# A change to a kernel

A Trainium2 kernel in raw Bass. Each change is traced through the code before it is run; then its result is given, and at the end why.

## The inputs

The reference program's inputs, by name, type and shape:

~~~text
x: float32 [32, 256, 512]
ctx_512: float32 [32, 256, 256]
L0_xattn_Wq: float32 [512, 512]
L0_xattn_bq: float32 [512]
L0_xattn_Wk: float32 [256, 512]
L0_xattn_bk: float32 [512]
L0_xattn_Wv: float32 [256, 512]
L0_xattn_bv: float32 [512]
L0_xattn_gamma: float32 [512]
L0_xattn_beta: float32 [512]
L1_xattn_Wq: float32 [512, 512]
L1_xattn_bq: float32 [512]
L1_xattn_Wk: float32 [256, 512]
L1_xattn_bk: float32 [512]
L1_xattn_Wv: float32 [256, 512]
L1_xattn_bv: float32 [512]
L1_xattn_Wo: float32 [512, 512]
L1_xattn_bo: float32 [512]
~~~

## The kernel

This version passes the check below. Parts that the changes do not touch are left out, as marked.

~~~python
from contextlib import ExitStack
import concourse.bass as bass
from concourse import mybir
F32 = mybir.dt.float32
F32R = mybir.dt.float32r
ALU = mybir.AluOpType
ACT = mybir.ActivationFunctionType
AX_X = mybir.AxisListType.X
P = 128
BANKS = 8
LOWEST = -3.4028235e38
EPS = 1e-6
FRONT = {"xT", "cT", "rb", "y", "s0", "rs", "wc", "pr"}
# ... lines 14 to 31 stand in the diff
    bank.update(zip(PREP0 + PREP1A + PREP1B + PREP1C, PREP_BANKS))
    return bank
BANK = place_banks()
def front_only(order):
    return [t for t in order if t[0] in FRONT]
def insert_after(order, tile, extra):
    at = order.index(tile) + 1
    return order[:at] + extra + order[at:]
# ... lines 40 to 52 stand in the diff
        n = 16 * (self.known // 2 + 1)
        return n if self.j is None else self.j * 16 + n
    def fill(self, tile):
        b = BANK[tile]
        def upto(order, end):
# ... lines 58 to 66 stand in the diff
    M, C = ctx.shape[1:]
    PAIRS = S // 2
    KD, KC = D // P, C // P
    J = 2 * T // P
    RT, RM = T // P, M // P
    SCALE = float(D) ** -0.5
    assert (T, M, D, C) == (256, 256, 512, 256) and wq0.shape == (D, D)
    x_rows = x.rearrange("s t d -> (s t) d")
    ctx_rows = ctx.rearrange("s m c -> (s m) c")
    out_rows = out.rearrange("s t d -> (s t) d")
    with ExitStack() as whole:
        def sb(name, shape, dt=F32, scope=whole):
            return scope.enter_context(nc.sbuf_tensor(name, shape, dt))
        def pair(name, shape, scope=whole):
            return sb(name + "_hi", shape, F32R, scope), sb(name + "_lo", shape, F32R, scope)
        def sem(name):
            return whole.enter_context(nc.semaphore(name))
        psum = [whole.enter_context(nc.psum_tensor(f"bank{b}", [P, 512], F32)) for b in range(BANKS)]
        ident = sb("ident", [P, P])
        ones_r = sb("ones_r", [P, P], F32R)
        WQK = [pair("wqk0", [P, KD, C]), pair("wqk1", [P, KD, C])]
        WV0 = pair("wv0", [P, KC, D])
        WVO = pair("wvo", [P, KC, D])
# ... lines 90 to 92 left out
        bv0_b = sb("bv0_b", [P, D])
        gamma_b = sb("gamma_b", [P, D])
        beta_b = sb("beta_b", [P, D])
        gamma_col, bv1_col = sb("gamma_col", [P, KD]), sb("bv1_col", [P, KD])
        gscale = sb("gscale", [P, KD])
        XN = [sb("x_even", [P, J, D]), sb("x_odd", [P, J, D])]
        ctxn = sb("ctxn", [P, J, C])
        XT = pair("xT", [P, KD, J * P])
        Y = pair("y", [P, KC, J * P])
        E0 = sb("e0", [P, 2, RM, T])
        N = sb("n", [P, J, D])
# ... lines 104 to 113 stand in the diff
        mv = sb("mv", [P, J, 2])
        var_eps = sb("var_eps", [P, J])
        rstd = sb("rstd", [P, J])
        waited = sb("waited", [P, 2])
        minus_half = sb("minus_half", [P, J])
        CT_even, CN_even = pair("cT_even", [P, KC, J * P]), pair("cn_even", [P, J, C])
        with ExitStack() as stage0:
            wq0_sb = sb("wq0_sb", [P, KD, D], scope=stage0)
            wk0_sb = sb("wk0_sb", [P, KC, D], scope=stage0)
            wv0_sb = sb("wv0_sb", [P, KC, D], scope=stage0)
            wqT0 = sb("wqT0", [P, KD, D], scope=stage0)
            wkT0 = sb("wkT0", [P, KD, C], scope=stage0)
        CT_odd, CN_odd = pair("cT_odd", [P, KC, J * P]), pair("cn_odd", [P, J, C])
        W = pair("w", [P, 2, RM, T])
        WC = pair("wc", [P, 2, KC, T])
        CT, CN = [CT_even, CT_odd], [CN_even, CN_odd]
        with ExitStack() as stage1:
            wq1_sb = sb("wq1_sb", [P, KD, D], scope=stage1)
# ... lines 132 to 136 left out
            wo1_sb = sb("wo1_sb", [P, KD, D], scope=stage1)
# ... lines 138 to 140 left out
            bq1_b = sb("bq1_b", [P, D], scope=stage1)
            bk1_b = sb("bk1_b", [P, D], scope=stage1)
# ... lines 143 to 145 left out
        Y1 = pair("y1", [P, KC, J * P])
        PT = pair("pt", [P, 2, RM, T])
        PC = pair("pc", [P, 2, KC, T])
        E1 = sb("e1", [P, 2, RT, M])
        R = sb("r", [P, J, D])
        filled = [sem(f"filled{b}") for b in range(BANKS)]
# ... lines 152 to 157 stand in the diff
        loaded = {n: sem(f"{n}_loaded") for n in
                  ("wk0", "wv0", "rows0", "rows1", "cols", "wq1", "wk1", "wv1", "wo1")}
# ... lines 160 to 169 stand in the diff
        stats_ready, mv_ready = sem("stats_ready"), sem("mv_ready")
        var_ready, rstd_ready, n_ready = sem("var_ready"), sem("rstd_ready"), sem("n_ready")
        prod_ready, r1_ready = sem("prod_ready"), sem("r1_ready")
        mx1_ready, top1_ready, neg1_ready, rinv1_ready = (sem("mx1_ready"), sem("top1_ready"),
                                                          sem("neg1_ready"), sem("rinv1_ready"))
        scaled_ready, resid_ready = sem("scaled_ready"), sem("resid_ready")
        block = whole.enter_context(nc.Block())
        def at(tile):
            return psum[BANK[tile]]
        def wait_filled(eng, it, name, k=0):
# ... lines 180 to 185 stand in the diff
                iteration(Iteration(PAIRS, 1, j))
                iteration(Iteration(PAIRS, 2, j))
            iteration(Iteration(PAIRS, PAIRS - 1))
            iteration(Iteration(PAIRS, PAIRS))
        @block.sync
        def _(sp):
            def known_early(it, value):
                if it.j is not None:
                    sp.compute_val(value)
                return value
            def rows_of(t, start):
                return t[bass.ds(start, J * P), :].rearrange("(j p) d -> p j d", p=P)
            def by_partition(v):
                return v.rearrange("(k p) -> p k", p=P)
            for k in range(KD):
                sp.dma_start(wq0_sb[:, k, :], wq0[k * P:(k + 1) * P, :]).then_inc(wq0_loaded[k], 16)
            sp.dma_start(wk0_sb[:], wk0.rearrange("(k p) e -> p k e", p=P)).then_inc(loaded["wk0"], 16)
            for t, v in ((bq0_b, bq0), (bk0_b, bk0)):
                sp.dma_start(t[:], v.partition_broadcast(P)).then_inc(loaded["rows0"], 16)
            sp.dma_start(XN[0][:], rows_of(x_rows, 0)).then_inc(x_loaded[0], 16)
            sp.dma_start(ctxn[:], rows_of(ctx_rows, 0)).then_inc(ctx_loaded, 16)
            sp.dma_start(wv0_sb[:], wv0.rearrange("(k p) e -> p k e", p=P)).then_inc(loaded["wv0"], 16)
            for t, v in ((bv0_b, bv0), (gamma_b, gamma), (beta_b, beta), (bo1_b, bo1)):
                sp.dma_start(t[:], v.partition_broadcast(P)).then_inc(rows_in_or_stored, 16)
            sp.dma_start(wq1_sb[:], wq1.rearrange("(k p) e -> p k e", p=P)).then_inc(loaded["wq1"], 16)
            for t, v in ((bq1_b, bq1), (bk1_b, bk1)):
                sp.dma_start(t[:], v.partition_broadcast(P)).then_inc(loaded["rows1"], 16)
            with nc.allow_non_contiguous_dma("two vectors, one element per partition"):
                for t, v in ((gamma_col, gamma), (bv1_col, bv1)):
                    sp.dma_start(t[:], by_partition(v)).then_inc(loaded["cols"], 16)
            sp.dma_start(wk1_sb[:], wk1.rearrange("(k p) e -> p k e", p=P)).then_inc(loaded["wk1"], 16)
            sp.dma_start(wv1_sb[:], wv1.rearrange("(k p) e -> p k e", p=P)).then_inc(loaded["wv1"], 16)
            sp.dma_start(wo1_sb[:], wo1.rearrange("(k p) e -> p k e", p=P)).then_inc(loaded["wo1"], 16)
            def iteration(it):
                more = it.j is not None or it.known < PAIRS - 1
                if more:
# ... lines 222 to 228 stand in the diff
                if more:
                    if it.back:
                        sp.wait_ge(n_ready, n_made)
                    sp.dma_start(XN[1 - it.parity][:], rows_of(x_rows, upcoming))\
                        .then_inc(x_loaded[1 - it.parity], 16)
# ... lines 234 to 245 stand in the diff
                n = it.fill((name, k))
                if it.j is not None or n > 1:
                    pe.wait_ge(emptied[BANK[name, k]], n - 1)
                return at((name, k))
            def end(mm, name, k=0):
                mm.then_inc(filled[BANK[name, k]], 1)
            def passes(w, m):
                return ((w[0], m[0]), (w[0], m[1]), (w[1], m[0]))
            def product(dst, terms, last=True, first=True):
                for n, (w, m) in enumerate(terms):
                    mm = pe.matmul(dst, w, m, start=first and n == 0, stop=last and n == len(terms) - 1)
                return mm
            def transposes(it, name, k, blocks):
                dst = begin(it, name, k)
# ... lines 260 to 262 left out
            def weight_products(it, L, wqT, wkT):
                for k in range(KD):
                    g, h = divmod(k, 2)
                    if h == 0:
                        dst = begin(it, f"wqk{L}", g)
                    for e in range(KD):
# ... lines 269 to 271 left out
                        mm = pe.matmul(dst[:, h * C:(h + 1) * C], wqT[:, e, k * P:(k + 1) * P], wkT[:, e, :],
                                       start=e == 0, stop=e == KD - 1)
                    if h == 1:
                        end(mm, f"wqk{L}", g)
            def spread(it, name, columns):
                transposes(it, name, 0, [columns[:, k:k + 1].to_broadcast([P, P]) for k in range(KD)])
            def transpose_kv(it, name, w, arrived):
                pe.wait_ge(arrived, 16)
                for g in range(2):
# ... lines 281 to 287 stand in the diff
                for k in range(KD):
                    pe.wait_ge(wq0_loaded[k], 16)
                    for e in range(KD):
                        mm = pe.transpose(at(("wqT0", e))[:, k * P:(k + 1) * P], wq0_sb[:, k, e * P:(e + 1) * P],
                                          ident[:])
                        if k == KD - 1:
                            end(mm, "wqT0", e)
                transpose_kv(it, "wkT0", wk0_sb, loaded["wk0"])
                weight_products(it, 0, wqT0, wkT0)
                pe.wait_ge(u_ready, 1)
                spread(it, "u0", terms[0])
            def prepare1a(it):
                pe.wait_ge(loaded["wq1"], 16)
                for e in range(KD):
                    transposes(it, "wqT1", e, [wq1_sb[:, k, e * P:(e + 1) * P] for k in range(KD)])
                transpose_kv(it, "wkT1", wk1_sb, loaded["wk1"])
            def prepare1b(it):
                transpose_kv(it, "wvT1", wv1_sb, loaded["wv1"])
                weight_products(it, 1, wqT1, wkT1)
                pe.wait_ge(dots_ready, (KD + KC + 1) + KD)
                spread(it, "q1", betaq)
# ... lines 309 to 325 stand in the diff
                for k in range(KD):
                    transposes(it, "xT", k, [xn[:, j, k * P:(k + 1) * P] for j in range(J)])
                pe.wait_ge(ctx_loaded, it.times(16, 16))
                for c in range(KC):
                    transposes(it, "cT", c, [ctxn[:, j, c * P:(c + 1) * P] for j in range(J)])
            def transpose_n(it):
                pe.wait_ge(n_ready, it.times(J, 0))
                for k in range(KD):
                    transposes(it, "nT", k, [N[:, j, k * P:(k + 1) * P] for j in range(J)])
            def project(it, name, source, wqk, src):
                dst = [begin(it, name, c) for c in range(KC)]
                for k in range(KD):
                    wait_emptied(pe, it, source, k)
                    for c in range(KC):
                        w = [h[:, k, c * P:(c + 1) * P] for h in wqk]
                        mm = product(dst[c][:], passes(w, [h[:, k, :] for h in src]),
                                     first=k == 0, last=k == KD - 1)
                        if k == KD - 1:
                            end(mm, name, c)
            def spread_r0(it):
                pe.wait_ge(r0s_ready, it.times(1, 1))
                spread(it, "rb", r0s)
            def scores0(it):
# ... lines 349 to 353 left out
                for b in range(2):
                    dst = begin(it, "s0", b)
# ... lines 356 to 364 left out
            def scores1(it):
                ct = CT[1 - it.parity]
                for c in range(KC):
                    wait_emptied(pe, it, "y1", c)
                for b in range(2):
                    dst = begin(it, "s1", b)
                    for tt in range(RT):
# ... lines 372 to 376 left out
                        mm = product(dst[:, tt * M:(tt + 1) * M], terms)
                    end(mm, "s1", b)
            def weigh(it, name, b, cn, probs):
                dst = begin(it, name, b)
                for ct in range(KC):
                    terms = []
                    for mt in range(RM):
                        terms += passes([h[:, b * RM + mt, ct * P:(ct + 1) * P] for h in cn],
                                        [h[:, b, mt, :] for h in probs])
# ... lines 386 to 405 stand in the diff
                    terms += passes([h[:, b, ct, tt * P:(tt + 1) * P] for h in left], [h[:, ct, :] for h in right])
                end(product(dst[:], terms), name, j)
            def iteration(it):
                begin_it = it.j is None and it.known == 0
                if begin_it:
                    prepare0(it)
                if it.front:
# ... lines 413 to 416 left out
                if it.back:
                    transpose_n(it)
                if it.front:
                    spread_r0(it)
                    scores0(it)
                if begin_it:
# ... lines 423 to 453 stand in the diff
        @block.scalar
        def _(act):
            def round_bank(it, name, k, dst, bias=None, scale=None):
                wait_filled(act, it, name, k)
                if bias is not None:
                    i = act.activation(dst, at((name, k))[:], ACT.Identity, bias=bias)
                elif scale is not None:
                    i = act.activation(dst, at((name, k))[:], ACT.Copy, scale=scale)
                else:
                    i = act.activation(dst, at((name, k))[:], ACT.Copy)
                i.then_inc(hi[name] if name in hi else prep_hi, 1)
            def prep_copy(it, name, k, dst, scale=1.0):
                wait_filled(act, it, name, k)
                src = at((name, k))[:, 0:dst.free_size()] if len(dst.shape) == 2 else at((name, k))[:]
                act.activation(dst, src, ACT.Copy, scale=scale).then_inc(emptied[BANK[name, k]], 1)
            def two(t, g):
                return t[:, 2 * g:2 * g + 2, :].rearrange("p k c -> p (k c)")
            def round_weights(it, L, k, scale):
                g, h = divmod(k, 2)
                wait_filled(act, it, f"wqk{L}", g)
                act.activation(WQK[L][0][:, k, :], at((f"wqk{L}", g))[:, h * C:(h + 1) * C], ACT.Copy,
                               scale=scale).then_inc(prep_hi, 1)
# ... lines 476 to 493 left out
            def cut_v0(it):
                act.wait_ge(loaded["wv0"], 16)
                act.activation(WV0[0][:], wv0_sb[:], ACT.Copy).then_inc(wv0_hi, 1)
            def prepare1c(it):
                prep_copy(it, "u1", 0, u_b[1][:])
                for c in range(KC):
                    round_bank(it, "wvo", c, WVO[0][:, c, :])
            def softmax0(it):
                for b in range(2):
                    act.wait_ge(neg0_ready, it.times(2, b + 1))
                    for mt in range(RM):
                        q = b * RM + mt
                        e = act.activation(E0[:, b, mt, :], E0[:, b, mt, :], ACT.Exp,
                                           bias=neg0[:, q:q + 1], accum_out=sum0[:, q:q + 1])
                    e.then_inc(exp0_ready, 1)
                for b in range(2):
                    act.wait_ge(rinv0_ready, it.times(2, b + 1))
                    for mt in range(RM):
                        q = b * RM + mt
                        act.activation(W[0][:, b, mt, :], E0[:, b, mt, :], ACT.Copy,
                                       scale=rinv0[:, q:q + 1]).then_inc(hi["w"], 1)
            def softmax1(it):
                for b in range(2):
                    act.wait_ge(neg1_ready, it.times(2, b - 1))
                    for tt in range(RT):
                        q = b * RT + tt
                        e = act.activation(E1[:, b, tt, :], at(("s1", b))[:, tt * M:(tt + 1) * M], ACT.Exp,
                                           bias=neg1[:, q:q + 1], accum_out=sum1[:, q:q + 1])
# ... lines 522 to 528 stand in the diff
                    act.activation(prod[j % 2][:], prod[j % 2][:], ACT.Copy,
                                   accum_out=r1[:, j:j + 1]).then_inc(r1_ready, 1)
            def halves(t, b):
                return t[:, b].rearrange("p k t -> p (k t)")
            def iteration(it):
                begin_it = it.j is None and it.known == 0
                if begin_it:
                    prepare0(it)
                if it.front:
# ... lines 538 to 541 left out
                    act.wait_ge(ctx_loaded, it.times(16, 16))
                    act.activation(CN[it.parity][0][:], ctxn[:], ACT.Copy).then_inc(hi["cn"], 1)
# ... lines 544 to 564 left out
                if it.front:
                    if begin_it:
                        act.wait_ge(rows_in_or_stored, 16 * ROWS)
# ... lines 568 to 583 left out
        def _(dve):
            rounded = {"prep": 0, "dots": 0}
            def low(it, name, k, dst, high, bias=None, scale=None, per=0, back=0):
                dve.wait_ge(hi[name], it.times(per, k + 1 - back * per))
# ... lines 588 to 592 left out
                i.then_inc(emptied[BANK[name, k]], 1)
            def low_weights(it, name, k, parts, bank_parts, scales):
                rounded["prep"] += len(parts)
                dve.wait_ge(prep_hi, rounded["prep"])
                for (high, lo), src, scale in zip(parts, bank_parts, scales):
                    i = dve.scalar_tensor_tensor(lo, src, scale, high.bitcast(F32), ALU.mult, ALU.subtract)
                i.then_inc(emptied[BANK[name, k]], 1)
            def low_wqk(it, L, scale_of):
                for g in range(KD // 2):
                    bank = at((f"wqk{L}", g))
# ... lines 603 to 617 left out
            def wk_bq(L, wk, bq, bk):
# ... lines 619 to 622 left out
                dve.tensor_scalar(ccol[L], dots[L][:, KD:], SCALE, None, ALU.mult).then_inc(c_ready, 1)
            def prepare0(it):
                for e in (1, 3):
                    wait_filled(dve, it, "wqT0", e)
                    dve.tensor_copy(wqT0[:, e, :], at(("wqT0", e))[:]).then_inc(emptied[BANK["wqT0", e]], 1)
                wait_filled(dve, it, "wkT0", 1)
                dve.tensor_copy(wkT0[:, 2:4, :].rearrange("p k c -> p (k c)"), at(("wkT0", 1))[:])\
                   .then_inc(emptied[BANK["wkT0", 1]], 1)
                dve.wait_ge(loaded["rows0"], 16 * 2)
                dve.wait_ge(loaded["wk0"], 16)
# ... lines 633 to 637 left out
                dve.tensor_scalar(terms[0][:, :KD], dots[0][:, :KD], SCALE, None, ALU.mult).then_inc(u_ready, 1)
                low_wqk(it, 0, lambda k: SCALE)
            def prepare1a(it):
                dve.wait_ge(loaded["cols"], 16 * 2)
                dve.tensor_scalar(gscale[:], gamma_col[:], SCALE, None, ALU.mult).then_inc(gscale_ready, 1)
            def cut_v0(it):
                dve.wait_ge(wv0_hi, 1)
                dve.tensor_tensor(WV0[1][:], wv0_sb[:], WV0[0][:].bitcast(F32), ALU.subtract).then_inc(wv0_ready, 1)
            def row_terms1(it):
                dve.wait_ge(loaded["wq1"], 16)
                dve.wait_ge(loaded["rows1"], 16 * 2)
# ... lines 649 to 651 left out
                dve.tensor_tensor(terms[1][:, :KD], dots[1][:, :KD], gscale[:], ALU.mult).then_inc(u_ready, 1)
            def beta_wq1(it):
                dve.wait_ge(rows_in_or_stored, 16 * ROWS)
                for e in range(KD):
                    wait_emptied(dve, it, "wqT1", e)
                    dot(betaq[:, e:e + 1], wqT1[:, e, :], beta_b[:])
                dots_done()
            def prepare1b(it):
                low_wqk(it, 1, lambda k: gscale[:, k:k + 1])
                wait_filled(dve, it, "q1")
                dve.tensor_tensor(bq1_b[:], at(("q1", 0))[:], bq1_b[:], ALU.add).then_inc(emptied[BANK["q1", 0]], 1)
            def column_terms1(it):
# ... lines 664 to 678 stand in the diff
                    wait_emptied(dve, it, "u0")
                for j in range(J):
                    if it.j is not None or it.known or j:
                        dve.wait_ge(r0_ready, it.times(J, j))
                    dve.tensor_tensor_reduce(RB[:], XN[it.parity][:, j, :], u_b[0][:], 1.0, 0.0, ALU.mult,
                                             ALU.add, r0[:, j:j + 1]).then_inc(r0_ready, 1)
                dve.wait_ge(r0_ready, it.times(J, J))
                dve.tensor_scalar(r0s[:], r0[:], ccol[0][:, KC:KC + 1], None, ALU.add).then_inc(r0s_ready, 1)
            def maxima0(it):
                for b in range(2):
                    if b == 0:
                        wait_emptied(dve, it, "rb")
                    wait_filled(dve, it, "s0", b)
                    dve.memset(waited[:, b:b + 1], 0.0)
                    for mt in range(RM):
# ... lines 694 to 697 left out
                        i.then_inc(*((emptied[BANK["s0", b]], 1) if mt == RM - 1 else (mx0_ready, 1)))
                    dve.wait_ge(mx0_ready, it.times(2, b + 1))
                    wait_emptied(dve, it, "s0", b)
                    q = slice(b * RM, (b + 1) * RM)
                    dve.tensor_scalar(neg0[:, q], mx0[:, q], -1.0, None, ALU.mult).then_inc(neg0_ready, 1)
            def maxima1(it):
                s = ccol[1][:, KC:KC + 1]
                dve.wait_ge(r1_ready, it.times(J, 0))
                for b in range(2):
                    wait_filled(dve, it, "s1", b)
                    q = slice(b * RT, (b + 1) * RT)
                    dve.tensor_reduce(mx1[:, q], at(("s1", b))[:].rearrange("p (t m) -> p t m", t=RT), AX_X,
                                      ALU.max).then_inc(mx1_ready, 1)
                    dve.wait_ge(mx1_ready, it.times(2, b - 1))
                    dve.scalar_tensor_tensor(top1[:, q], r1[:, q], s, mx1[:, q], ALU.add, ALU.add)\
                       .then_inc(top1_ready, 1)
                    dve.wait_ge(top1_ready, it.times(2, b - 1))
                    dve.scalar_tensor_tensor(neg1[:, q], r1[:, q], s, top1[:, q], ALU.add, ALU.subtract)\
                       .then_inc(neg1_ready, 1)
            def normalise0(it):
                for b in range(2):
                    dve.wait_ge(exp0_ready, it.times(2, b + 1))
                    q = slice(b * RM, (b + 1) * RM)
                    dve.reciprocal(rinv0[:, q], sum0[:, q]).then_inc(rinv0_ready, 1)
                for b in range(2):
                    for mt in range(RM):
                        q = b * RM + mt
                        dve.wait_ge(hi["w"], it.times(2 * RM, q + 1))
# ... lines 726 to 731 stand in the diff
                    wait_filled(dve, it, "pr", j)
                    dve.wait_ge(x_biased, it.times(J, j + 1))
                    dve.tensor_tensor(xn[:, j, :], at(("pr", j))[:], xn[:, j, :], ALU.add)\
                       .then_inc(emptied[BANK["pr", j]], 1)
                def statistics(j):
                    wait_emptied(dve, it, "pr", j)
                    dve.bn_stats(stats[:, j, :], xn[:, j, :]).then_inc(stats_ready, 1)
                def aggregate(b):
                    for j in range(b * RT, (b + 1) * RT):
                        dve.bn_aggr(mv[:, j, :], stats[:, j, :]).then_inc(mv_ready, 1)
                    dve.wait_ge(mv_ready, it.times(J, (b + 1) * RT))
                    q = slice(b * RT, (b + 1) * RT)
                    dve.tensor_scalar(var_eps[:, q], mv[:, q, 1], EPS, None, ALU.add).then_inc(var_ready, 1)
                def normalise(j):
# ... lines 746 to 756 stand in the diff
                    low(it, "pt", b, halves(PT[1], b), halves(PT[0], b), per=2, back=1)
                if it.front:
                    add(0)
                    statistics(0)
                    add(1)
                if it.back:
                    cut_pt(0)
                    cut_pt(1)
                if it.front:
# ... lines 766 to 771 stand in the diff
                    add(2)
                    aggregate(0)
                    statistics(2)
                if it.back:
                    cut_pc(0)
                if it.front:
                    if it.back:
                        wait_filled(dve, it, "nT", KD - 1)
                        dve.wait_ge(scaled_ready, it.times(J, 0))
                    normalise(0)
# ... lines 782 to 805 stand in the diff
                begin_it = it.j is None and it.known == 0
                if begin_it:
                    prepare0(it)
                if it.front:
                    for k in range(KD):
                        low(it, "xT", k, XT[1][:, k, :], XT[0][:, k, :], per=KD)
                    for c in range(KC):
                        low(it, "cT", c, CT[it.parity][1][:, c, :], CT[it.parity][0][:, c, :], per=KC)
# ... lines 814 to 831 left out
                if it.back:
                    for c in range(KC):
                        low(it, "y1", c, Y1[1][:, c, :], Y1[0][:, c, :], bias=ccol[1][:, c:c + 1], per=KC, back=1)
                if it.front:
                    wait_filled(dve, it, "rs")
                    for j in range(J):
                        q = slice(j * P, (j + 1) * P)
                        i = dve.tensor_tensor_reduce(halves(E0, 0)[:, q], at(("rs", 0))[:, q], ident[:], 1.0, 0.0, ALU.mult,
                                                     ALU.add, rs[:, j:j + 1])
                    i.then_inc(emptied[BANK["rs", 0]], 1)
                    for b in range(2):
# ... lines 843 to 848 stand in the diff
                if begin_it:
                    prepare1c(it)
            run(dve, iteration)
        @block.gpsimd
        def _(pool):
            pool.memset(ones_r[:].bitcast(F32), 1.0).then_inc(consts_ready, 1)
# ... lines 855 to 857 left out
                               pattern=[[-1, P]], channel_multiplier=1).then_inc(ident_ready, 1)
            pool.memset(minus_half[:], -0.5).then_inc(consts_ready, 1)
            pool.wait_ge(consts_ready, 2)
            def cut_ctx(it):
# ... lines 862 to 867 stand in the diff
                    q = slice(b * RT, (b + 1) * RT)
                    pool.tensor_tensor(rstd[:, q], var_eps[:, q], minus_half[:, q], ALU.pow).then_inc(rstd_ready, 1)
            def row_products(it, blocks):
                for j in blocks:
                    pool.wait_ge(n_ready, it.times(J, j + 1 - J))
# ... lines 873 to 891 stand in the diff
                if it.back:
                    row_products(it, (0, 1))
                    if it.front:
                        scale_n(it)
# ... lines 896 to 902 stand in the diff
                    add_beta(it, (2, 3))
                if it.front:
                    rstds(it)
            def guarded(it):
                if it.j is None and it.known == 0:
                    iteration(it)
                    wait_emptied(pool, it, "u1")
                    pool.wait_ge(beta_ready, 1)
# ... lines 911 to 931 left out
~~~

## The check

Each version is built for the chip and then run in the instruction-level simulator with its race detector on. The run must end, and the outputs must be finite and agree with the reference within bounds. A version can fail by a data race, a semaphore race, a deadlock, NaN or inf, wrong values, a read of memory that it has not written, or a refusal by the build. The simulator fills memory that was never written with NaN and refuses most reads of bytes that still belong to an earlier tile.

## Change 1, to the kernel above

~~~diff
--- before.py
+++ after.py
@@ -14,18 +14,18 @@
 def tiles(name, n):
     return [(name, k) for k in range(n)]
 STEADY = (tiles("xT", 4) + tiles("cT", 2) + tiles("y", 2) + tiles("nT", 4) + tiles("rb", 1) + tiles("s0", 2)
-          + tiles("y1", 2) + tiles("rs", 1) + tiles("wc", 2) + tiles("s1", 2) + tiles("pr", 2) + tiles("pt", 2)
+          + tiles("y1", 2) + [("wc", 0), ("rs", 0), ("wc", 1)] + tiles("s1", 2) + tiles("pr", 2) + tiles("pt", 2)
           + [("pr", 2), ("pc", 0), ("pr", 3), ("pc", 1)] + tiles("out", 4))
 PREP0 = tiles("wqT0", 4) + tiles("wkT0", 2) + tiles("wqk0", 2) + tiles("u0", 1)
 PREP1A = tiles("wqT1", 4) + tiles("wkT1", 2)
 PREP1B = tiles("wvT1", 2) + tiles("wqk1", 2) + tiles("q1", 1)
-PREP1C = tiles("u1", 1) + tiles("wvo", 2) + tiles("bo1", 1)
-PREP_BANKS = (7, 0, 1, 2, 3, 4, 5, 6, 7) + (0, 1, 2, 3, 4, 5) + (6, 7, 2, 3, 4) + (3, 6, 7, 4)
+PREP1C = tiles("u1", 1) + tiles("bo1", 1) + tiles("wvo", 2)
+PREP_BANKS = (7, 0, 1, 2, 3, 4, 5, 6, 7) + (0, 1, 2, 3, 4, 5) + (6, 7, 2, 3, 4) + (3, 4, 6, 7)
 def place_banks():
     bank, turn = {}, 0
     for t in STEADY:
         if t[0] in ("rb", "rs"):
-            bank[t] = (turn + (3 if t[0] == "rb" else 5)) % BANKS
+            bank[t] = (turn + (3 if t[0] == "rb" else 4)) % BANKS
         else:
             bank[t] = turn % BANKS
             turn += 1
@@ -40,13 +40,17 @@
 FIRST = insert_after(insert_after(insert_after(front_only(STEADY), ("y", 1), PREP1A), ("s0", 1), PREP1B),
                      ("pr", 3), PREP1C)
 FIRST = PREP0 + FIRST
-LAST = [t for t in STEADY if t[0] not in FRONT]
+LATE = ("late", 3)
+BANK[LATE] = 0
+BEFORE_LAST = [t for t in STEADY if t != ("out", 3)]
+LAST = insert_after([t for t in STEADY if t[0] not in FRONT], ("y1", 1), [LATE])
 class Iteration:
     def __init__(self, pairs, known, j=None):
         self.pairs, self.known, self.j = pairs, known, j
         self.front = j is not None or known < pairs
         self.back = j is not None or known > 0
         self.parity = known % 2
+        self.before_last, self.last = j is None and known == pairs - 1, j is None and known == pairs
     def times(self, per, plus):
         return self.known * per + plus if self.j is None else self.j * (2 * per) + (self.known * per + plus)
     def loads(self):
@@ -58,9 +62,11 @@
             return sum(1 for t in order[:end] if BANK[t] == b)
         if self.j is None and self.known == 0:
             return upto(FIRST, FIRST.index(tile) + 1)
-        order = LAST if self.j is None and self.known == self.pairs else STEADY
-        steady = upto(STEADY, len(STEADY))
-        return self.times(steady, upto(FIRST, len(FIRST)) - steady + upto(order, order.index(tile) + 1))
+        first, steady = upto(FIRST, len(FIRST)), upto(STEADY, len(STEADY))
+        if self.last:
+            before = first + (self.known - 2) * steady + upto(BEFORE_LAST, len(BEFORE_LAST))
+            return before + upto(LAST, LAST.index(tile) + 1)
+        return self.times(steady, first - steady + upto(STEADY, STEADY.index(tile) + 1))
 def two_cross_attentions(nc, x, ctx, wq0, bq0, wk0, bk0, wv0, bv0, gamma, beta,
                          wq1, bq1, wk1, bk1, wv1, bv1, wo1, bo1, out):
     S, T, D = x.shape
@@ -104,10 +110,11 @@
         rs = sb("rs", [P, J])
         prod = [sb("prod0", [P, D]), sb("prod1", [P, D])]
         bias2 = sb("bias2", [P, D])
+        w_lo_sum = Y[1][:, 0, :]
         r0 = sb("r0", [P, J])
         r0s = sb("r0s", [P, J])
         RB = sb("rb", [P, J * P])
-        bias = [prod[0], prod[1], bias2, RB]
+        bias = [prod[0][:], prod[1][:], bias2[:], RB[:]]
         mx0, neg0, sum0, rinv0 = (sb(n, [P, J]) for n in ("mx0", "neg0", "sum0", "rinv0"))
         r1, mx1, top1, neg1, sum1, rinv1 = (sb(n, [P, J]) for n in ("r1", "mx1", "top1", "neg1", "sum1", "rinv1"))
         stats = sb("stats", [P, J, 6])
@@ -152,6 +159,7 @@
         emptied = [sem(f"emptied{b}") for b in range(BANKS)]
         x_loaded = [sem("x_even_loaded"), sem("x_odd_loaded")]
         ctx_loaded = sem("ctx_loaded")
+        last_stored = sem("last_stored")
         ROWS = 4
         rows_in_or_stored = sem("rows_in_or_stored")
         wq0_loaded = [sem(f"wq0_block{k}_loaded") for k in range(KD)]
@@ -160,10 +168,10 @@
         ident_ready, consts_ready, zeroed = sem("ident_ready"), sem("consts_ready"), sem("zeroed")
         wv0_hi, wv0_ready, gscale_ready = sem("wv0_rounded"), sem("wv0_ready"), sem("gscale_ready")
         dots_ready, u_ready, c_ready = sem("dots_ready"), sem("u_ready"), sem("c_ready")
-        beta_ready = sem("beta_ready")
+        bvwo_ready, beta_ready = sem("bvwo_ready"), sem("beta_ready")
         prep_hi = sem("prep_hi")
         hi = {n: sem(f"{n}_hi_ready") for n in ("xT", "cT", "cn", "y", "w", "wc", "nT", "y1", "pt", "pc")}
-        cn_lo, w_lo = sem("cn_lo_ready"), sem("w_lo_ready")
+        cn_lo, w_lo, w_lo_added = sem("cn_lo_ready"), sem("w_lo_ready"), sem("w_lo_added")
         r0_ready, r0s_ready, exp0_ready = sem("r0_ready"), sem("r0s_ready"), sem("exp0_ready")
         mx0_ready, neg0_ready, rinv0_ready = sem("mx0_ready"), sem("neg0_ready"), sem("rinv0_ready")
         bias_ready, x_biased = sem("bias_ready"), sem("x_biased")
@@ -180,6 +188,9 @@
             eng.wait_ge(filled[BANK[name, k]], it.fill((name, k)))
         def wait_emptied(eng, it, name, k=0):
             eng.wait_ge(emptied[BANK[name, k]], it.fill((name, k)))
+        before_last = Iteration(PAIRS, PAIRS - 1)
+        def residual_of(it):
+            return XN[1 - before_last.parity] if it.last else R
         def run(eng, iteration):
             iteration(Iteration(PAIRS, 0))
             with eng.Fori(0, (PAIRS - 2) // 2) as j:
@@ -222,7 +233,7 @@
                     upcoming = known_early(it, it.times(J * P, J * P))
                     cT_filled = known_early(it, it.fill(("cT", KC - 1)))
                     cn_cut = known_early(it, it.times(1, 1))
-                if it.back:
+                if it.back and not it.last:
                     finished = known_early(it, it.times(J * P, -J * P))
                     n_made = known_early(it, it.times(J, 0))
                     out_made = [known_early(it, it.fill(("out", j))) for j in range(J)]
@@ -234,12 +245,22 @@
                     sp.wait_ge(filled[BANK["cT", KC - 1]], cT_filled)
                     sp.wait_ge(cn_lo, cn_cut)
                     sp.dma_start(ctxn[:], rows_of(ctx_rows, upcoming)).then_inc(ctx_loaded, 16)
-                if it.back:
+                if it.back and not it.before_last and not it.last:
                     for j in range(J):
                         sp.wait_ge(emptied[BANK["out", j]], out_made[j])
                     sp.dma_start(rows_of(out_rows, finished), R[:]).then_inc(rows_in_or_stored, 16)
+                if it.last:
+                    for j in range(J - 1):
+                        wait_emptied(sp, before_last, "out", j)
+                    wait_emptied(sp, it, *LATE)
+                    sp.dma_start(rows_of(out_rows, (PAIRS - 2) * J * P), R[:]).then_inc(rows_in_or_stored, 16)
+                    for j in range(J):
+                        wait_emptied(sp, it, "out", j)
+                        start = ((PAIRS - 1) * J + j) * P
+                        sp.dma_start(out_rows[start:start + P, :], residual_of(it)[:, j, :]).then_inc(last_stored, 16)
             run(sp, iteration)
-            sp.wait_ge(rows_in_or_stored, 16 * (ROWS + PAIRS))
+            sp.wait_ge(rows_in_or_stored, 16 * (ROWS + PAIRS - 1))
+            sp.wait_ge(last_stored, 16 * J)
         @block.tensor
         def _(pe):
             def begin(it, name, k=0):
@@ -281,7 +302,7 @@
                     transposes(it, name, g, [w[:, c, e * P:(e + 1) * P]
                                              for e in (2 * g, 2 * g + 1) for c in range(KC)])
             def warm_up():
-                for _ in range(8):
+                for _ in range(5):
                     pe.matmul(psum[0][:], ones_r[:], ones_r[:, 0:1].to_broadcast([P, 512]), start=True, stop=True)
             def prepare0(it):
                 pe.wait_ge(ident_ready, 2)
@@ -309,17 +330,16 @@
             def prepare1c(it):
                 pe.wait_ge(u_ready, 2)
                 spread(it, "u1", terms[1])
+                pe.wait_ge(bvwo_ready, 3)
+                dst = begin(it, "bo1")
+                end(product(dst[:], [(ones_r[:].bitcast(F32), wq1_sb[:, 0, :])]), "bo1")
                 for g in range(2):
                     wait_emptied(pe, it, "wvT1", g)
                 pe.wait_ge(loaded["wo1"], 16)
-                pe.wait_ge(loaded["cols"], 16 * 2)
                 for c in range(KC):
                     dst = begin(it, "wvo", c)
                     end(product(dst[:, :D], [(wvT1[:, h, c * P:(c + 1) * P], wo1_sb[:, h, :])
                                              for h in range(KD)]), "wvo", c)
-                dst = begin(it, "bo1")
-                end(product(dst[:, :D], [(bv1_col[:, h:h + 1].to_broadcast([P, P]), wo1_sb[:, h, :])
-                                         for h in range(KD)]), "bo1")
             def transpose_inputs(it):
                 xn = XN[it.parity]
                 pe.wait_ge(x_loaded[it.parity], it.loads())
@@ -386,20 +406,22 @@
                     mm = product(dst[:, ct * T:(ct + 1) * T], terms)
                 end(mm, name, b)
             def weigh0(it, b):
+                pe.wait_ge(w_lo, it.times(2 * RM, (b + 1) * RM))
                 if b == 0:
                     pe.wait_ge(cn_lo, it.times(1, 1))
                 weigh(it, "wc", b, CN[it.parity], W)
             def row_sums(it):
-                pe.wait_ge(w_lo, it.times(2 * RM, 2 * RM))
+                pe.wait_ge(w_lo_added, it.times(1, 1))
                 dst = begin(it, "rs")
-                end(product(dst[:], [(ones_r[:], h[:, :, mt, :]) for mt in range(RM) for h in W]), "rs")
+                end(product(dst[:], [(ones_r[:], W[0][:, :, mt, :]) for mt in range(RM)] + [(ones_r[:], w_lo_sum)]),
+                    "rs")
             def transpose_probs(it, b):
                 wait_emptied(pe, it, "s1", b)
                 transposes(it, "pt", b, [E1[:, b, tt, mt * P:(mt + 1) * P] for mt in range(RM) for tt in range(RT)])
-            def apply(it, name, source, j, left, right):
+            def apply(it, name, j, source, left, right):
                 b, tt = divmod(j, RT)
                 if tt == 0:
-                    wait_emptied(pe, it, source, b)
+                    wait_emptied(pe, before_last if name == "late" else it, source, b)
                 dst = begin(it, name, j)
                 terms = []
                 for ct in range(KC):
@@ -423,31 +445,33 @@
                     prepare1b(it)
                 if it.back:
                     project(it, "y1", "nT", WQK[1], NT)
-                if it.front:
+                if it.last:
+                    apply(it, *LATE, "pc", PC, WVO)
+                if it.front:
+                    weigh0(it, 0)
                     row_sums(it)
-                    weigh0(it, 0)
                     weigh0(it, 1)
                 if it.back:
                     scores1(it)
                 if it.front:
                     if begin_it:
                         pe.wait_ge(wv0_ready, 1)
-                    apply(it, "pr", "wc", 0, WC, WV0)
-                    apply(it, "pr", "wc", 1, WC, WV0)
+                    apply(it, "pr", 0, "wc", WC, WV0)
+                    apply(it, "pr", 1, "wc", WC, WV0)
                 if it.back:
                     transpose_probs(it, 0)
                     transpose_probs(it, 1)
                 for b in range(2):
                     if it.front:
-                        apply(it, "pr", "wc", 2 + b, WC, WV0)
+                        apply(it, "pr", 2 + b, "wc", WC, WV0)
                     if it.back:
                         wait_emptied(pe, it, "pt", b)
                         weigh(it, "pc", b, CN[1 - it.parity], PT)
                 if begin_it:
                     prepare1c(it)
                 if it.back:
-                    for j in range(J):
-                        apply(it, "out", "pc", j, PC, WVO)
+                    for j in range(J - 1 if it.before_last else J):
+                        apply(it, "out", j, "pc", PC, WVO)
             pe.wait_ge(consts_ready, 1)
             warm_up()
             run(pe, iteration)
@@ -522,7 +546,7 @@
                     e.then_inc(emptied[BANK["s1", b]], 1)
             def bias_of_rows(it, j):
                 wait_emptied(act, it, "rs")
-                act.activation(bias[j][:], bv0_b[:], ACT.Copy, scale=rs[:, j:j + 1]).then_inc(bias_ready, 1)
+                act.activation(bias[j], bv0_b[:], ACT.Copy, scale=rs[:, j:j + 1]).then_inc(bias_ready, 1)
             def row_terms(it, blocks):
                 for j in blocks:
                     act.wait_ge(prod_ready, it.times(J, j + 1 - J))
@@ -664,15 +688,16 @@
                 wait_emptied(dve, it, "q1")
                 dve.wait_ge(loaded["wk1"], 16)
                 wk_bq(1, wk1_sb, bq1_b, bk1_b)
-            def prepare1c(it):
-                for c in range(KC):
-                    low_weights(it, "wvo", c, [[h[:, c, :] for h in WVO]], [at(("wvo", c))[:]], [1.0])
+            def finish_beta(it):
                 wait_filled(dve, it, "bo1")
                 dve.wait_ge(rows_in_or_stored, 16 * ROWS)
                 dve.tensor_tensor(bo1_b[:], at(("bo1", 0))[:, 0:D], bo1_b[:], ALU.add)\
                    .then_inc(emptied[BANK["bo1", 0]], 1)
                 wait_emptied(dve, it, "bo1")
                 dve.tensor_tensor(beta_b[:], beta_b[:], bo1_b[:], ALU.add).then_inc(beta_ready, 1)
+            def prepare1c(it):
+                for c in range(KC):
+                    low_weights(it, "wvo", c, [[h[:, c, :] for h in WVO]], [at(("wvo", c))[:]], [1.0])
             def row_terms0(it):
                 dve.wait_ge(x_loaded[it.parity], it.loads())
                 if it.j is None and it.known == 0:
@@ -726,6 +751,12 @@
                         dve.scalar_tensor_tensor(W[1][:, b, mt, :], E0[:, b, mt, :], rinv0[:, q:q + 1],
                                                  W[0][:, b, mt, :].bitcast(F32), ALU.mult, ALU.subtract)\
                            .then_inc(w_lo, 1)
+            def output(it, j, name="out", pair_of=None):
+                wait_filled(dve, it, name, j)
+                dve.wait_ge(resid_ready, (pair_of or it).times(J, j + 1 - J))
+                r = residual_of(pair_of or it)
+                dve.scalar_tensor_tensor(r[:, j, :], at((name, j))[:], rinv1[:, j:j + 1], r[:, j, :],
+                                         ALU.mult, ALU.add).then_inc(emptied[BANK[name, j]], 1)
             def norm_and_output(it):
                 xn = XN[it.parity]
                 def add(j):
@@ -746,11 +777,6 @@
                     dve.wait_ge(rstd_ready, it.times(2, j // RT + 1))
                     dve.tensor_scalar(N[:, j, :], xn[:, j, :], mv[:, j, 0:1], rstd[:, j:j + 1], ALU.subtract,
                                       ALU.mult).then_inc(n_ready, 1)
-                def output(j):
-                    wait_filled(dve, it, "out", j)
-                    dve.wait_ge(resid_ready, it.times(J, j + 1 - J))
-                    dve.scalar_tensor_tensor(R[:, j, :], at(("out", j))[:], rinv1[:, j:j + 1], R[:, j, :],
-                                             ALU.mult, ALU.add).then_inc(emptied[BANK["out", j]], 1)
                 def cut_pc(b):
                     low(it, "pc", b, halves(PC[1], b), halves(PC[0], b), per=2, back=1)
                 def cut_pt(b):
@@ -766,6 +792,8 @@
                     statistics(1)
                 if it.back:
                     wait_emptied(dve, it, "s1", 1)
+                    if it.last:
+                        wait_emptied(dve, it, *LATE)
                     dve.reciprocal(rinv1[:], sum1[:]).then_inc(rinv1_ready, 1)
                 if it.front:
                     dve.wait_ge(stats_ready, it.times(J, RT))
@@ -782,24 +810,33 @@
                     normalise(1)
                     add(3)
                     statistics(3)
+                if it.before_last:
+                    dve.wait_ge(stats_ready, it.times(J, J))
+                    aggregate(1)
                 if it.back:
                     cut_pc(1)
-                    dve.wait_ge(rinv1_ready, it.times(1, 0))
-                    output(0)
-                if it.front:
-                    dve.wait_ge(stats_ready, it.times(J, J))
-                    if it.back:
-                        output(1)
-                    aggregate(1)
-                if it.back:
-                    if not it.front:
-                        output(1)
-                    output(2)
-                if it.front:
+                if it.before_last:
                     normalise(2)
                     normalise(3)
                 if it.back:
-                    output(3)
+                    dve.wait_ge(rinv1_ready, it.times(1, 0))
+                    output(it, 0)
+                    if it.front and not it.before_last:
+                        dve.wait_ge(stats_ready, it.times(J, J))
+                    output(it, 1)
+                if it.front and not it.before_last:
+                    if not it.back:
+                        dve.wait_ge(stats_ready, it.times(J, J))
+                    aggregate(1)
+                    if not it.back:
+                        finish_beta(it)
+                if it.back:
+                    output(it, 2)
+                if it.front and not it.before_last:
+                    normalise(2)
+                    normalise(3)
+                if it.back and not it.before_last:
+                    output(it, 3)
             def halves(t, b):
                 return t[:, b].rearrange("p k t -> p (k t)")
             def iteration(it):
@@ -843,6 +880,8 @@
                         low(it, "wc", b, halves(WC[1], b), halves(WC[0], b), per=2)
                 if begin_it:
                     column_terms1(it)
+                if it.last:
+                    output(it, J - 1, "late", before_last)
                 if it.back:
                     maxima1(it)
                 norm_and_output(it)
@@ -862,6 +901,16 @@
                 pool.wait_ge(hi["cn"], it.times(1, 1))
                 pool.tensor_tensor(CN[it.parity][1][:], ctxn[:], CN[it.parity][0][:].bitcast(F32), ALU.subtract)\
                     .then_inc(cn_lo, 1)
+            def bv_wo():
+                pool.wait_ge(loaded["wo1"], 16)
+                pool.wait_ge(loaded["cols"], 16 * 2)
+                pool.wait_ge(u_ready, 2)
+                pool.tensor_tensor(wq1_sb[:], wo1_sb[:], bv1_col[:].unsqueeze(2).to_broadcast([P, KD, D]), ALU.mult)\
+                    .then_inc(bvwo_ready, 1)
+                for half in (2, 1):
+                    pool.wait_ge(bvwo_ready, 3 - half)
+                    pool.tensor_tensor(wq1_sb[:, 0:half, :], wq1_sb[:, 0:half, :], wq1_sb[:, half:2 * half, :],
+                                       ALU.add).then_inc(bvwo_ready, 1)
             def rstds(it):
                 for b in range(2):
                     pool.wait_ge(var_ready, it.times(2, b + 1))
@@ -873,19 +922,26 @@
                     if j >= 2:
                         pool.wait_ge(r1_ready, it.times(J, j - 1 - J))
                     pool.tensor_tensor(prod[j % 2][:], N[:, j, :], u_b[1][:], ALU.mult).then_inc(prod_ready, 1)
+            def add_w_lo(it):
+                pool.wait_ge(w_lo, it.times(2 * RM, 2 * RM))
+                pool.tensor_tensor(w_lo_sum.rearrange("p (b t) -> p b t", b=2), W[1][:, :, 0, :].bitcast(F32),
+                                   W[1][:, :, 1, :].bitcast(F32), ALU.add).then_inc(w_lo_added, 1)
             def add_bias(it):
                 xn = XN[it.parity]
                 for j in range(J):
                     pool.wait_ge(bias_ready, it.times(J, j + 1))
-                    pool.tensor_tensor(xn[:, j, :], bias[j][:], xn[:, j, :], ALU.add).then_inc(x_biased, 1)
+                    pool.tensor_tensor(xn[:, j, :], bias[j], xn[:, j, :], ALU.add).then_inc(x_biased, 1)
             def scale_n(it):
-                pool.wait_ge(rows_in_or_stored, it.times(16, 16 * (ROWS - 1)))
+                if not it.last:
+                    pool.wait_ge(rows_in_or_stored, it.times(16, 16 * (ROWS - 1)))
+                r = residual_of(it)
                 for j in range(J):
-                    pool.tensor_tensor(R[:, j, :], N[:, j, :], gamma_b[:], ALU.mult).then_inc(scaled_ready, 1)
+                    pool.tensor_tensor(r[:, j, :], N[:, j, :], gamma_b[:], ALU.mult).then_inc(scaled_ready, 1)
             def add_beta(it, blocks):
+                r = residual_of(it)
                 for j in blocks:
                     pool.wait_ge(scaled_ready, it.times(J, j + 1 - J))
-                    pool.tensor_tensor(R[:, j, :], R[:, j, :], beta_b[:], ALU.add).then_inc(resid_ready, 1)
+                    pool.tensor_tensor(r[:, j, :], r[:, j, :], beta_b[:], ALU.add).then_inc(resid_ready, 1)
             def iteration(it):
                 if it.front:
                     cut_ctx(it)
@@ -896,7 +952,12 @@
                     row_products(it, (2, 3))
                     if not it.front:
                         scale_n(it)
+                if it.front:
+                    add_w_lo(it)
+                if it.back:
                     add_beta(it, (0, 1))
+                if it.j is None and it.known == 0:
+                    bv_wo()
                 if it.front:
                     add_bias(it)
                 if it.back:
~~~

### Trace

1. Hunks in order.
- STEADY puts "rs" between "wc" 0 and 1, offset 4; PREP1C puts "bo1" before "wvo".
- LATE takes bank 0; BEFORE_LAST and LAST are new orders; `fill` gets a last-iteration branch.
- `w_lo_sum` aliases `Y[1][:, 0, :]`; `bias` becomes APs.
- New semaphores: `last_stored`, `bvwo_ready`, `w_lo_added`.
- `residual_of` gives XN in the last iteration; SP stores R late, then four row blocks.
- PE: 5 warm-ups, "bo1" from `wq1_sb`, `weigh0` waits `w_lo`, `row_sums` uses the sum, "late" added, out 3 dropped in the last-but-one iteration.
- DVE: `finish_beta`, `output` and their reordering.
- Pool: `bv_wo`, `add_w_lo`, residual target.

2. Banks by hand. xT 0-3, cT 4,5, y 6,7, nT 0-3; rb at turn 12 gives 7; s0 4,5; y1 6,7; wc0 0; rs at turn 17 gives (17+4)%8 = 5; wc1 1; s1 2,3; pr0,1 4,5; pt 6,7; pr2 0, pc0 1, pr3 2, pc1 3; out 4-7. The old rs was (16+5)%8 = 5, so no bank moves. In the prep, u1 3, bo1 4, wvo 6,7 also stay. PE order is y1, wc0, rs, wc1, s1, which matches STEADY.

3. Fill counts at the end. Is the last iteration's base right? Iterations are 0, then PAIRS-2 steady ones, then PAIRS-1 without out 3. With known = PAIRS the code gives `first + (self.known - 2) * steady + upto(BEFORE_LAST, ...)`: the same sum. Only bank 7 loses a fill, and out 3 is the last tile of STEADY, so no earlier fill number in the last-but-one iteration shifts. LAST is nT 0-3, y1 6,7, late 0, s1, pt, pc, out. Late in bank 0 follows nT0, and `begin` waits until that is emptied.

4. "late" operands. `apply(it, *LATE, "pc", PC, WVO)` has j=3, so b=1, tt=1 and no source wait. Is PC ready? In the last-but-one iteration out 2 (tt=0) already waited for pc 1 on PE, an earlier wait in the same stream. PC is rewritten only after the last iteration's pc fills, which PE issues after late; the Trainium skill says matmuls complete in program order. DVE's `output(it, J - 1, "late", before_last)` needs the old rinv1 and R. `wait_emptied(dve, it, *LATE)` stands before `dve.reciprocal(rinv1[:], sum1[:])`, and the last iteration's residual is in XN. This closes.

5. XN as the last residual. PAIRS is even by the loop, so before_last.parity = 1 and the target is XN[0], x of pair PAIRS-2. Iteration PAIRS-1 has `more` false, so no DMA refills it. Pool writes after `row_products` waited for n_ready of pair PAIRS-1, which is after DVE's last read of XN[0]; PE's transposes of it were consumed earlier by DVE. `output` waits resid_ready and SP waits each out's emptied. Closed.

6. Stores. The steady iterations give PAIRS-2, the last gives one of R: ROWS + PAIRS - 1, as waited. Pool's wait in iteration PAIRS-1 wants PAIRS-2 stores, exactly those issued before. The row starts (PAIRS-2)*512 and ((PAIRS-1)*4+j)*128 tile the output. `last_stored` receives four DMAs and is waited only at 64, the full total, so partial counts cannot satisfy it.

7. w_lo_sum. Writer: Pool, after `w_lo` reaches 2*RM = 4 in the first iteration. Is PE still reading Y? DVE raises w_lo only after `maxima0` waited for both s0 fills, and scores0 is the reader of Y. Does the next y overwrite the sum early? DVE runs `wait_filled(dve, it, "rs")` first, and its next y low cut is later on that queue. That same wait orders Pool's read of W[1] before DVE's next write of it, since rs needs w_lo_added. Shapes: the output viewed as [128,2,256], inputs `W[1][:, :, mt, :]` [128,2,256]; all SBUF, so legal for Pool, and F32R output matches what `cut_ctx` writes. The row sum is high mt 0,1 plus low 0+1: the same quantity as before.

8. weigh0 waits (b+1)*2 of the four increments. DVE raises them b-major with one increment per instruction on a strict FIFO queue, so 2 means both mt of b=0.

9. New cycle through Pool? rs now needs Pool past row_products(2,3), hence ACT's r1 for blocks 0 and 1. The ACT placement of row_terms is left out. Bias rows reuse prod[0] and prod[1], so in printed logic ACT's row_terms must come before the bias copies that wait on rs; whether a wc round stands ahead of them is not visible. Pool's scale_n wait is on the preceding iteration's store, which SP issues without needing this iteration's rs. No cycle in the printed lines.

10. bv_wo overwrites wq1_sb. Readers: PE's prepare1a and DVE's row_terms1. Pool has already waited in `add_w_lo`, and s0 comes after prepare1a on PE. `pool.wait_ge(u_ready, 2)` is raised at the end of row_terms1. Could that call sit after rs or x_biased and lock up? The printed tail of DVE's iteration from y1 on contains no such call, so it lies in the left-out stretch ahead of rs. The counts: multiply gives 1; half=2 waits 1 and gives 2; half=1 waits 2 and gives 3. PE waits 3. Slices 0:2+2:4, then 0+1, sum all four k blocks; ones then sum partitions, which equals bv1·Wo. The fp32 operands match by bitcast, [128,512] into one bank.

11. Reuse of stage1 memory. wq1_sb is 8 KiB at the scope's start, and NT (2 × 8 KiB) is allocated first after that scope. NT is first written in iteration 1 after an nT fill, later on PE than bo1. wo1_sb is read by Pool before bvwo_ready 3, so PE's passing bo1 implies those reads finished.

12. finish_beta sits before normalise(2) in iteration 0. PE reaches bo1 after pr 3 and u1; bank 4 needs pr0 emptied by add(0). Neither needs normalise(2). Pool gets to bv_wo before add_bias, needing u_ready and loads only. wvo cuts remain last. No lock.

13. DVE reorder in iteration PAIRS-1: stats wait, aggregate(1), cut_pc(1), normalise 2 and 3, then out 0-2. normalise needs Pool's rstds, which come after add_beta and add_bias and need no output. N's overwritten rows 2,3: maxima1 waited all r1, so Pool's products were read, and scaled_ready and nT were waited before normalise(0). Steady order is unchanged: output 0, 1, aggregate, 2, normalise, 3.

14. Nothing traced fails. The riskiest new access is Pool's write of `w_lo_sum` into live Y, closed by `pool.wait_ge(w_lo, it.times(2 * RM, 2 * RM))` ahead and the rs wait on DVE behind. The residual doubt is ACT's unseen order in step 9. The forecast is a pass.

Verdict before the run: it passes the check (chance of passing: 83 in 100).

### Result

The version failed with a data race.

~~~text
RaceCondition: Single-core race (core 0)
READ(n) without proper synchronization with prior op WRITE(n) which is DVE instruction #118, but this READ is only synchronized with DVE instructions through #117.
Prior Instruction I-2284 : DVE TensorScalarPtr wait:S[rstd_ready]>=2 out=[dt.float32@n_set+1024:[[2048, 128], [1, 512]]] in=[dt.float32@x_even_set+1024:[[2048, 128], [1, 512]], dt.float32@mv_set+4:[[8, 128], [1, 1]], dt.float32@rstd_set+2:[[4, 128], [1, 1]]] op0=AluOpType.subtract reverse0=False op1=AluOpType.mult reverse1=False apply_transpose=False is_tensor_scalar_addr=False is_scalar_tensor_tensor=False is_tensor_tensor_scan=False negate_second_output=False  update:S[n_ready]++1
Current Instruction I-2940 :  PL TensorTensor out=[dt.float32@r_set+1024:[[2048, 128], [1, 512]]] in=[dt.float32@n_set+1024:[[2048, 128], [1, 512]], dt.float32@gamma_b_set:[[512, 128], [1, 512]]] op=AluOpType.mult  update:S[scaled_ready]++1
~~~

## Trying a fix

The message: Pool's `scale_n` reads block 2 of `n` (offset 1024) unordered after DVE #118, `normalise(2)` of iteration 0; Pool's waits cover DVE only through #117. In iteration 1, `row_products(it, (0, 1))` waits `n_ready` for 2, and the store wait wants 64, which the four row loads alone give. Formerly `beta_ready` ordered the rest: it was raised in `prepare1c`, after `normalise(3)`. The call `finish_beta(it)` now raises it before `normalise(2)`. Moving "bo1" ahead of "wvo" also took PE's wvo reads from under that wait; whether R overlies one of their operands is not visible in the printed lines. A repair must order Pool behind both. Waiting for the last wvo bank to be emptied does so; an `n_ready` wait in `scale_n` would cover only N. Later iterations have the preceding store, or `row_products` over all blocks.

~~~diff
--- before.py
+++ after.py
@@ -969,4 +969,5 @@
                     iteration(it)
                     wait_emptied(pool, it, "u1")
+                    wait_emptied(pool, it, "wvo", KC - 1)
                     pool.wait_ge(beta_ready, 1)
                 else:
~~~

DVE's last `low_weights` of iteration 0 follows `normalise(3)` and waits for ACT's rounding of both wvo banks, hence for PE's reads. Its increment therefore covers N and the possible overlap under R. Pool has issued all of iteration 0 by then, so wvo needs nothing later from it, and no cycle appears. The count is bank 7's first-iteration fill. The main risk is a second fault in the new last iteration, which the run had not reached. Chance of passing: 82 in 100.

The patched version passed the check.

The run confirms the order for N; the patched version was not run on a chip. The patch cures it but adds order: in `guarded` Pool also waits for the wvo cuts, giving up the earlier release by "bo1". "A repair must order Pool behind both" is not shown: the message asks only for N, and the overlap with R guesses at left-out lines. An `n_ready` wait in `scale_n` would order the reported read alone, and it would leave PE's wvo reads unordered if R does overlie one of their operands.

## Why change 1 failed

The deciding rule, from the Trainium skill's overview, is that engines run in parallel and synchronize only through semaphores: a wait covers the signalling engine only up to the increment it counts. Before the change, `pool.wait_ge(beta_ready, 1)` in `guarded` protected rows 2 and 3 of N, because its increment stood behind `normalise(3)` on DVE. A chip could read N early, though how often is not run.

The trace in hindsight. Step 12 left the gap. It followed `finish_beta` to its new place and asked only whether anything locks: "Neither needs normalise(2). … No lock." It never asked what the old position of the `beta_ready` increment had ordered for Pool.

Step 13 checked N only for overwriting, never for whether Pool's read of rows 2 and 3 in `scale_n` waits for their write. Step 6 tested the store wait at iteration PAIRS-1, where it does protect, and not at iteration 1, where 64 is met with no store at all. Step 9 is false there for the same reason: it says that the `scale_n` wait "is on the preceding iteration's store", and in iteration 1 there is none. In step 5, Pool's wait on all of N holds only for the last iteration, where `scale_n` follows `row_products(it, (2, 3))`.

The printed code sufficed: `if it.front: scale_n(it)` stands between the two `row_products` calls, `guarded` shows `pool.wait_ge(beta_ready, 1)`, and the diff shows `finish_beta(it)` above `normalise(2)`. Step 14 therefore named the wrong riskiest access.

To carry over. When an increment moves earlier on its engine, list every wait on that semaphore and check which instructions, on that engine and on the engines it had waited for, only the old position covered for the waiter, in the first iterations as well, where a store count may still demand nothing.
